# A change to a kernel

A Trainium2 kernel in Tile. Each change is traced through the code before it is run; then its result is given, and at the end why.

## The inputs

From the reference program:

~~~python
kernel_name = 'mk_seq_preln_d1_jaxref_r4_29c9e0'
_drawn_inputs = setup_inputs
def setup_inputs(seed: int=0):
    np.random.seed(seed)
    _w = jnp.asarray
    def _L0_attn_setup():
        import jax, jax.numpy as jnp
        import numpy as np
        NUM_HEADS = 16
        def _l2_normalize_complex(z):
            n = jnp.sqrt(jnp.sum(jnp.abs(z) ** 2, axis=-1, keepdims=True))
            return z / n
        key = jax.random.key(seed)
        k1, k2, k3, k4 = jax.random.split(key, 4)
        B, S, D = (4, 1024, 512)
        scale = 1.0 / np.sqrt(D)
        return {'x': jax.random.normal(k1, (B, S, D), dtype=jnp.float32), 'W_q': jax.random.normal(k2, (D, D), dtype=jnp.float32) * scale, 'W_kv': jax.random.normal(k3, (D, D), dtype=jnp.float32) * scale, 'W_o': jax.random.normal(k4, (D, D), dtype=jnp.float32) * scale}
    _L0_attn_in = _L0_attn_setup()
    def _L0_ffn_setup():
        import jax, jax.numpy as jnp
        import numpy as np
        B, S, H, I = (1, 64, 512, 1536)
        def _quantized_matmul(x, w, scale):
            wq = w.astype(jnp.float8_e4m3fn).astype(x.dtype)
            y = jnp.einsum('bsi,io->bso', x, wq)
            return y * scale
        key = jax.random.key(seed)
        ks = jax.random.split(key, 7)
        return {'x': jax.random.normal(ks[0], (B, S, H), dtype=jnp.float32), 'gate_w': jax.random.normal(ks[1], (H, I), dtype=jnp.float32) * 0.02, 'up_w': jax.random.normal(ks[2], (H, I), dtype=jnp.float32) * 0.02, 'down_w': jax.random.normal(ks[3], (I, H), dtype=jnp.float32) * 0.02, 'gate_scale': jax.random.uniform(ks[4], (I,), dtype=jnp.float32, minval=0.5, maxval=1.5), 'up_scale': jax.random.uniform(ks[5], (I,), dtype=jnp.float32, minval=0.5, maxval=1.5), 'down_scale': jax.random.uniform(ks[6], (H,), dtype=jnp.float32, minval=0.5, maxval=1.5)}
    _L0_ffn_in = _L0_ffn_setup()
    _d = {'L0_attn_x': _L0_attn_in['x'], 'L0_attn_W_q': _L0_attn_in['W_q'], 'L0_attn_W_kv': _L0_attn_in['W_kv'], 'L0_attn_W_o': _L0_attn_in['W_o'], 'L0_ffn_gate_w': _L0_ffn_in['gate_w'], 'L0_ffn_up_w': _L0_ffn_in['up_w'], 'L0_ffn_down_w': _L0_ffn_in['down_w'], 'L0_ffn_gate_scale': _L0_ffn_in['gate_scale'], 'L0_ffn_up_scale': _L0_ffn_in['up_scale'], 'L0_ffn_down_scale': _L0_ffn_in['down_scale']}
    _x0 = _d['L0_attn_x']
    _d['L0_attn_x'] = jax.random.normal(jax.random.fold_in(jax.random.key(seed), 1), (4, 512, 512), dtype=_x0.dtype)
    del _x0
    return _d
def setup_inputs(seed=0):
    import zlib
    import numpy as np
    out = dict(_drawn_inputs(seed))
    spreads = {}
    factors = {}
    for name, (base, spread) in spreads.items():
        noise = np.random.default_rng([zlib.crc32(name.encode()), seed]).standard_normal(out[name].shape)
        drawn = base * np.exp(spread * noise) if base else spread * noise
        out[name] = jnp.asarray(drawn.astype(out[name].dtype))
    for name, factor in factors.items():
        out[name] = (out[name] * factor).astype(out[name].dtype)
    return out
~~~

## The kernel

This version passes the check below.

~~~python
from contextlib import ExitStack
import concourse.bass as bass
import concourse.tile as tile
from concourse import mybir
from concourse._compat import with_exitstack
F32 = mybir.dt.float32
I32 = mybir.dt.int32
F32R = mybir.dt.float32r
AF = mybir.ActivationFunctionType
ALU = mybir.AluOpType
AX = mybir.AxisListType
PSUM = bass.MemoryType.PSUM
P = 128
HD = 32
HK = HD // 2
EPS = 1e-5
E4M3_MIN_NORMAL = 2.0**-6
E4M3_OVERFLOW = 464.0
ROUNDER = 1.5 * 2.0**20
DOWN = 2.0**-40
HUGE = 2.0**127
@with_exitstack
def tile_fft_attention_then_fp8_ffn(
    ctx: ExitStack,
    tc: tile.TileContext,
    x: bass.AP,
    w_q: bass.AP,
    w_kv: bass.AP,
    w_oT: bass.AP,
    gate_w: bass.AP,
    up_w: bass.AP,
    down_w: bass.AP,
    gate_scale: bass.AP,
    up_scale: bass.AP,
    down_scale: bass.AP,
    tables: bass.AP,
    out: bass.AP,
):
    nc = tc.nc
    B, S, D = x.shape
    FF = gate_w.shape[1]
    H = D // HD
    KC = D // P
    MC = FF // P
    TC = S // P
    NB = FF // S
    ctx.enter_context(tc.manual_schedule())
    const = ctx.enter_context(tc.tile_pool(name="const", bufs=1))
    big = ctx.enter_context(tc.tile_pool(name="big", bufs=6))
    work = ctx.enter_context(tc.tile_pool(name="work", bufs=2))
    ps = ctx.enter_context(tc.tile_pool(name="ps", bufs=2, space=PSUM))
    dram = ctx.enter_context(tc.tile_pool(name="dram", bufs=1, space=bass.MemoryType.DRAM))
    chunks = [(b, c) for b in range(B) for c in range(TC)]
    N = len(chunks)
    tab = const.tile([P, 4, P], F32, name="tab")
    nc.sync.dma_start(tab[:, :2, :], tables[:, :2, :])
    fwd, ident, inv, tri = (tab[:, i, :] for i in range(4))
    xt = {}
    def load_x(i):
        b, c = chunks[i]
        t = work.tile([P, D], F32, tag="x", name=f"x_{b}_{c}", bufs=6)
        nc.sync.dma_start(t, x[b, c * P : (c + 1) * P, :])
        xt[i] = t
    def big_tile(name, dtype=F32):
        return big.tile([P, KC, D], dtype, tag="big", name=name)
    raw = []
    for i, w in enumerate((w_q, w_kv, w_oT)):
        t = big_tile(f"raw{i}")
        for j in range(KC):
            nc.sync.dma_start(t[:, j, :], w[j * P : (j + 1) * P, :])
            if (i, j) == (0, 1):
                load_x(0)
        raw.append(t)
        if i == 0:
            load_x(1)
        elif i == 1:
            nc.sync.dma_start(tab[:, 2:, :], tables[:, 2:, :])
            load_x(2)
    gus = const.tile([P, 2, MC], F32, name="gus")
    dsc = const.tile([P, D], F32, name="dsc")
    nc.scalar.dma_start(gus[:, 0, :], gate_scale)
    nc.scalar.dma_start(gus[:, 1, :], up_scale)
    nc.scalar.dma_start(dsc, down_scale.partition_broadcast(P))
    over = const.tile([P, 1], F32, name="over")
    nc.gpsimd.memset(over, -E4M3_OVERFLOW * DOWN * HUGE)
    table = const.tile([P, 1], F32, name="table")
    nc.gpsimd.memset(table, 0.0)
    nc.scalar.activation(table, table, AF.Silu)
    nhalf = const.tile([P, H], F32, name="nhalf")
    nc.gpsimd.memset(nhalf, -0.5)
    tri_r = const.tile([P, P], F32R, name="tri_r")
    wg = const.tile([P, KC, FF], F32R, name="wg")
    wu = const.tile([P, KC, FF], F32R, name="wu")
    wd = const.tile([P, MC, D], F32R, name="wd")
    y_all = dram.tile([B, TC, P, D], F32, name="y_all")
    wq = big_tile("wq")
    wkv = big_tile("wkv")
    wo = big_tile("wo")
    def fold_in(w, r):
        pw = [ps.tile([P, D], F32, tag="acc", name=f"pw{i}", bufs=4) for i in range(KC)]
        for j in range(KC):
            for i in range(KC):
                nc.tensor.matmul(
                    pw[i][:, j * P : (j + 1) * P],
                    lhsT=r[:, j, i * P : (i + 1) * P],
                    rhs=fwd,
                    start=True,
                    stop=True,
                )
        for i in range(KC):
            (nc.scalar.copy, nc.vector.tensor_copy)[i % 2](w[:, i, :], pw[i])
    def fold_out(w, r):
        for j in range(KC):
            pw = ps.tile([P, D], F32, tag="acc", name="pw", bufs=4)
            nc.tensor.matmul(pw, lhsT=inv, rhs=r[:, j, :], start=True, stop=True)
            nc.scalar.copy(w[:, j, :], pw)
    U1 = 12
    QN = 1024
    QH = QN // D
    units = []
    for n in range(NB):
        for dst, src in ((wg, gate_w), (wu, up_w), (wd, down_w)):
            for k in range(0, KC, QH):
                if src is down_w:
                    to = dst[:, n * KC + k : n * KC + k + QH, :]
                else:
                    to = dst[:, k : k + QH, n * D : (n + 1) * D]
                units.append((to, src, n, k))
    staged = {}
    quant = {}
    def load_unit(u):
        _, src, n, k = units[u]
        if k == 0:
            t = big_tile("rawf")
            if src is down_w:
                rows = src[n * KC * P : (n + 1) * KC * P, :]
            else:
                rows = src[:, n * D : (n + 1) * D]
            nc.sync.dma_start(t, rows.rearrange("(k p) n -> p k n", p=P))
            staged[u] = staged[u + 1] = t
    def quant_abs(u):
        if u >= len(units):
            return
        k = units[u][3]
        w = staged[u][:, k : k + QH, :]
        a = work.tile([P, QH, D], F32, tag="qa", name=f"qa_{u}")
        nc.scalar.activation(a, w, AF.Abs, scale=DOWN)
        quant[u] = (w, a)
    def quant_step(u):
        if u not in quant:
            return
        w, a = quant[u]
        m = work.tile([P, QH, D], F32, tag="qm", name=f"qm_{u}", bufs=1)
        nc.vector.tensor_scalar(
            m.bitcast(I32), a.bitcast(I32), 0x7F800000, None, ALU.bitwise_and
        )
        if u < U1:
            nc.scalar.activation(a, a, AF.Identity, scale=HUGE, bias=over)
        else:
            nc.gpsimd.tensor_scalar(a, a, -E4M3_OVERFLOW * DOWN, HUGE, ALU.add, ALU.mult)
        quant[u] = (w, a, m)
    def quant_floor(u):
        if u in quant:
            _, a, m = quant[u]
            nc.vector.scalar_tensor_tensor(m, a, E4M3_MIN_NORMAL * DOWN, m, ALU.max, ALU.max)
    def quant_round(u, part=None):
        if u in quant:
            w, a, m = quant[u]
            if part != 1:
                nc.vector.scalar_tensor_tensor(a, m, ROUNDER / DOWN, w, ALU.mult, ALU.add)
            if part != 0:
                nc.vector.scalar_tensor_tensor(
                    units[u][0], m, -ROUNDER / DOWN, a, ALU.mult, ALU.add
                )
    def stats(src, name):
        st = work.tile([P, 6], F32, tag="st6", name=f"st_{name}", bufs=3)
        nc.vector.bn_stats(st, src)
        mv = work.tile([P, 2], F32, tag="mv", name=f"mv_{name}", bufs=5)
        nc.vector.bn_aggr(mv, st)
        rstd = work.tile([P, 1], F32, tag="rstd", name=f"rstd_{name}", bufs=5)
        nc.vector.tensor_scalar(rstd, mv[:, 1:2], EPS, None, ALU.add)
        nc.gpsimd.tensor_tensor(rstd, rstd, nhalf[:, 0:1], ALU.pow)
        return mv, rstd
    def normed(src, mv_rstd, name):
        mv, rstd = mv_rstd
        xn = work.tile([P, D], F32, tag="xn", name=f"xn_{name}", bufs=3)
        nc.vector.tensor_scalar(xn, src, mv[:, 0:1], rstd, ALU.subtract, ALU.mult)
        return xn
    def transpose(src, name):
        pt = ps.tile([P, KC, P], F32, tag="tp", name=f"pt_{name}")
        for k in range(KC):
            nc.tensor.transpose(pt[:, k, :], src[:, k * P : (k + 1) * P], ident)
        return pt
    def heads(t):
        return t.rearrange("p (h f) -> p h f", f=HD)
    st_x, xns, xnTs, pqs, sss, rns, qns, kns, carries, cums, qvs, qvTs, pos = (
        {} for _ in range(13)
    )
    def nm(i):
        return "%d_%d" % chunks[i]
    def x_stats(i):
        st_x[i] = stats(xt[i], f"a{nm(i)}")
    def x_norm(i):
        xns[i] = normed(xt[i], st_x.pop(i), f"a{nm(i)}")
    def x_transpose(i):
        pt = transpose(xns.pop(i), f"a{nm(i)}")
        xnTs[i] = work.tile([P, KC, P], F32, tag="T", name=f"xnT_{nm(i)}", bufs=3)
        nc.scalar.copy(xnTs[i], pt)
    def spectrum(i, j):
        if j == 1:
            pqs[i] = {}
        pq = ps.tile([P, D], F32, tag="acc", name=f"pq{j}_{nm(i)}", bufs=4)
        w = (wq, wkv)[j]
        for k in range(KC):
            nc.tensor.matmul(
                pq, lhsT=xnTs[i][:, k, :], rhs=w[:, k, :], start=k == 0, stop=k == KC - 1
            )
        pqs[i][j] = pq
    def squares(i, j):
        sq = work.tile([P, D], F32, tag="tmp", name=f"sq{j}_{nm(i)}")
        nc.scalar.activation(sq, pqs[i][j], AF.Square)
        ss = work.tile([P, H], F32, tag=f"ss{j}", name=f"ss{j}_{nm(i)}")
        nc.vector.tensor_reduce(ss, heads(sq), AX.X, ALU.add)
        sss[i, j] = ss
    def norms(i, j):
        rns[i, j] = work.tile([P, H], F32, tag=f"rn{j}", name=f"rn{j}_{nm(i)}")
        nc.gpsimd.tensor_tensor(rns[i, j], sss.pop((i, j)), nhalf, ALU.pow)
    def scaled(i, j, t):
        nc.vector.tensor_tensor(
            heads(t),
            heads(pqs[i][j]),
            rns[i, j].unsqueeze(2).to_broadcast([P, H, HD]),
            ALU.mult,
        )
    def k_scaled(i):
        kn = work.tile([P, D], F32, tag="kn", name=f"kn_{nm(i)}")
        scaled(i, 1, kn)
        if i in carries:
            row = carries.pop(i)
            nc.vector.tensor_tensor(kn[:1, :], kn[:1, :], row, ALU.add)
        kh = work.tile([P, D], F32R, tag="kh", name=f"kh_{nm(i)}", bufs=3)
        kl = work.tile([P, D], F32R, tag="kl", name=f"kl_{nm(i)}", bufs=3)
        nc.scalar.copy(kh, kn)
        kns[i] = (kn, kh, kl)
    def k_low(i):
        kn, kh, kl = kns[i]
        nc.vector.tensor_tensor(kl, kn, kh.bitcast(F32), ALU.subtract)
    def q_scaled(i):
        qns[i] = work.tile([P, D], F32, tag="qn", name=f"qn_{nm(i)}")
        scaled(i, 0, qns[i])
    def running(i):
        cum = ps.tile([P, D], F32, tag="b", name=f"cum_{nm(i)}")
        for n, v in enumerate(kns[i][1:]):
            nc.tensor.matmul(cum, lhsT=tri_r, rhs=v, start=n == 0, stop=n == 1)
        cums[i] = cum
    def carry(i):
        if chunks[i][1] + 1 < TC:
            end = work.tile([P, D], F32, tag="end", name=f"end_{nm(i)}")
            nc.scalar.copy(end[P - 32 :, :], cums[i][P - 32 :, :])
            row = work.tile([1, D], F32, tag="row", name=f"row_{nm(i)}")
            nc.scalar.dma_start(row, end[P - 1 :, :])
            carries[i + 1] = row
    def products(i):
        qn, cum = qns.pop(i), cums.pop(i)
        qv = work.tile([P, D], F32, tag="qv", name=f"qv_{nm(i)}")
        cross = work.tile([P, D], F32, tag="cross", name=f"cross_{nm(i)}", bufs=1)
        qh, ch, xh = heads(qn), heads(cum), heads(cross)
        nc.vector.tensor_tensor(qv, qn, cum, ALU.mult)
        nc.vector.tensor_tensor(xh[:, :, :HK], qh[:, :, :HK], ch[:, :, HK:], ALU.mult)
        nc.vector.tensor_tensor(xh[:, :, HK:], qh[:, :, HK:], ch[:, :, :HK], ALU.mult)
        qvs[i] = (qv, cross)
    def combined(i):
        qv, cross = qvs[i]
        vh, xh = heads(qv), heads(cross)
        nc.gpsimd.tensor_tensor(
            vh[:, :, 1:HK], vh[:, :, 1:HK], vh[:, :, HK + 1 :], ALU.subtract
        )
        nc.gpsimd.tensor_tensor(
            vh[:, :, HK + 1 :], xh[:, :, 1:HK], xh[:, :, HK + 1 :], ALU.add
        )
    def v_transpose(i):
        pt = transpose(qvs.pop(i)[0], f"v{nm(i)}")
        qvTs[i] = work.tile([P, KC, P], F32, tag="T", name=f"qvT_{nm(i)}", bufs=3)
        nc.scalar.copy(qvTs[i], pt)
    def project(i):
        po = ps.tile([P, D], F32, tag="b", name=f"po_{nm(i)}")
        qvT = qvTs.pop(i)
        for k in range(KC):
            nc.tensor.matmul(
                po, lhsT=qvT[:, k, :], rhs=wo[:, k, :], start=k == 0, stop=k == KC - 1
            )
        pos[i] = po
    def finish(i):
        b, c = chunks[i]
        y = xt.pop(i)
        nc.vector.tensor_tensor(y, pos.pop(i), y, ALU.add)
        nc.sync.dma_start(y_all[b, c], y)
    ys, yhs, yls, st_y = {}, {}, {}, {}
    def load_y(b):
        ys[b] = big_tile(f"ys_{b}")
        nc.sync.dma_start(ys[b], y_all[b].rearrange("c p d -> p c d"))
    def y_stats(b, c):
        st_y[b, c] = stats(ys[b][:, c, :], f"f{b}_{c}")
    def y_norm(b, c):
        if c == 0:
            yhs[b] = big_tile(f"yh_{b}", F32R)
            yls[b] = big_tile(f"yl_{b}", F32R)
        xns["y", b, c] = normed(ys[b][:, c, :], st_y.pop((b, c)), f"f{b}_{c}")
    def y_transpose(b, c):
        pt = transpose(xns.pop(("y", b, c)), f"f{b}_{c}")
        s = slice(c * P, (c + 1) * P)
        hi, lo = yhs[b][:, :, s], yls[b][:, :, s]
        nc.scalar.copy(hi, pt)
        nc.vector.tensor_tensor(lo, pt, hi.bitcast(F32), ALU.subtract)
    def ffn(b, on_pe, between, behind):
        yh, yl = yhs.pop(b), yls.pop(b)
        y = ys.pop(b)
        fused = {}
        pd = []
        for m in range(MC + 1):
            if m < MC:
                pgu = []
                for j, w in enumerate((wg, wu)):
                    p = ps.tile([P, S], F32, tag="b", name=f"gu{j}_{b}_{m}")
                    for k in range(KC):
                        for v in (yh, yl):
                            nc.tensor.matmul(
                                p,
                                lhsT=w[:, k, m * P : (m + 1) * P],
                                rhs=v[:, k, :],
                                start=k == 0 and v is yh,
                                stop=k == KC - 1 and v is yl,
                            )
                    pgu.append(p)
                    if j == 0:
                        on_pe(m, 0)
                g = work.tile([P, S], F32, tag="tmp", name=f"g_{b}_{m}")
                nc.scalar.activation(g, pgu[0], AF.Silu, scale=gus[:, 0, m : m + 1])
                f = work.tile([P, S], F32, tag="qn", name=f"f_{b}_{m}")
                nc.vector.scalar_tensor_tensor(
                    f, pgu[1], gus[:, 1, m : m + 1], g, ALU.mult, ALU.mult
                )
                fh = work.tile([P, S], F32R, tag="kh", name=f"fh_{b}_{m}", bufs=3)
                fl = work.tile([P, S], F32R, tag="kl", name=f"fl_{b}_{m}", bufs=3)
                nc.scalar.copy(fh, f)
                between(m)
                nc.vector.tensor_tensor(fl, f, fh.bitcast(F32), ALU.subtract)
                fused[m] = (fh, fl)
                on_pe(m, 1)
            last = b == B - 1
            if last and m == MC - 2:
                ready = []
            elif last and m == MC - 1:
                ready = [m - 2]
            elif last and m == MC:
                ready = [m - 2, m - 1]
            else:
                ready = [m - 1] if m > 0 else []
            for c in range(TC if ready else 0):
                if m == 1:
                    pd.append(ps.tile([P, D], F32, tag="acc", name=f"pd_{b}_{c}", bufs=4))
                for n in ready:
                    for v in fused[n]:
                        nc.tensor.matmul(
                            pd[c],
                            lhsT=v[:, c * P : (c + 1) * P],
                            rhs=wd[:, n, :],
                            start=n == 0 and v is fused[n][0],
                            stop=n == MC - 1 and v is fused[n][1],
                        )
            if m < MC:
                behind(m)
        for c in range(TC):
            o = work.tile([P, D], F32, tag="x", name=f"o_{b}_{c}", bufs=6)
            nc.vector.tensor_tensor(o, pd[c], dsc, ALU.mult)
            add = nc.vector if b == B - 1 and c % 2 else nc.gpsimd
            add.tensor_tensor(o, o, y[:, c, :], ALU.add)
            nc.sync.dma_start(out[b, c * P : (c + 1) * P, :], o)
    def pair(n):
        return range(2 * n, 2 * n + 2) if 0 <= n < TC // 2 else ()
    def at(f, i, *more):
        if 0 <= i < N:
            f(i, *more)
    x_stats(0)
    x_norm(0)
    fold_in(wq, raw[0])
    x_transpose(0)
    x_stats(1)
    x_norm(1)
    x_stats(2)
    fold_in(wkv, raw[1])
    nc.vector.tensor_copy(tri_r, tri)
    turn = [0] + list(range(2, U1 + 1))
    for i in range(N):
        u = turn.index(i) if i in turn else None
        at(spectrum, i, 1)
        if i == 0:
            load_unit(0)
            fold_out(wo, raw[2])
            squares(0, 1)
            quant_abs(0)
        if i == N - 6:
            load_y(0)
        at(finish, i - 3)
        at(load_x, i + 3)
        at(k_scaled, i - 1)
        if u:
            quant_step(u)
        at(k_low, i - 1)
        if i == 1:
            quant_floor(0)
            quant_round(0)
        at(x_norm, i + 2)
        if i > 0:
            squares(i, 1)
        at(norms, i, 1)
        at(x_transpose, i + 1)
        if i != 2:
            at(v_transpose, i - 2)
        for c in pair(i - (N - 4)):
            y_stats(0, c)
        at(q_scaled, i - 1)
        at(spectrum, i, 0)
        if i == 2:
            v_transpose(0)
        if u:
            quant_floor(u)
        squares(i, 0)
        for c in pair(i - (N - 2)):
            y_transpose(0, c)
        at(running, i - 1)
        at(carry, i - 1)
        for c in pair(i - (N - 3)):
            y_norm(0, c)
        at(products, i - 1)
        at(combined, i - 1)
        if u == 0:
            quant_step(0)
        norms(i, 0)
        at(x_stats, i + 3)
        if u:
            quant_round(u)
        if i + 1 in turn:
            u = turn.index(i + 1)
            load_unit(u)
            quant_abs(u)
        at(project, i - 2)
    for u in range(U1, len(units)):
        load_unit(u)
    finish(N - 3)
    k_scaled(N - 1)
    k_low(N - 1)
    q_scaled(N - 1)
    parts = []
    for u in range(U1, len(units)):
        parts += [(quant_step, u), (quant_floor, u), (quant_round, u, 0), (quant_round, u, 1)]
    def next_part():
        if parts:
            f, *of = parts.pop(0)
            if f is quant_step:
                quant_abs(of[0])
            f(*of)
    for b in range(B):
        def on_pe(m, part, b=b):
            if part == 0:
                if b == 0 and m < 2:
                    v_transpose(N - 2 + m)
                if b == 0 and m == 1:
                    finish(N - 2)
                return
            if b == 0 and m == 0:
                running(N - 1)
                products(N - 1)
                combined(N - 1)
                project(N - 2)
            if b + 1 < B and m >= MC - 2:
                for c in pair(m - (MC - 2)):
                    y_transpose(b + 1, c)
        def between(m, b=b):
            if b == 0 and m > 0:
                next_part()
        def behind(m, b=b):
            if b == 0:
                if m == 1:
                    project(N - 1)
                    finish(N - 1)
                for _ in range(2 if m > 0 else 1):
                    next_part()
            if b + 1 < B:
                if m == 4:
                    load_y(b + 1)
                for c in pair(m - (MC - 3)):
                    y_norm(b + 1, c)
                for c in pair(m - (MC - 4)):
                    y_stats(b + 1, c)
        ffn(b, on_pe, between, behind)
def _tables():
    import numpy as np
    n = np.arange(HD)[:, None]
    k = np.arange(1, HK)[None, :]
    a = 2.0 * np.pi * ((n * k) % HD) / HD
    one, alt = np.ones((HD, 1)), 1.0 - 2.0 * (n % 2)
    rt = 1.0 / np.sqrt(HD)
    fwd = np.concatenate([one * rt, np.cos(a) / 4, alt * rt, np.sin(a) / 4], axis=1)
    inv = np.concatenate([one, np.cos(a), alt, np.sin(a)], axis=1) / HD
    t = np.zeros((P, 4, P), np.float32)
    t[:, 0] = np.kron(np.eye(P // HD), fwd)
    t[:, 1] = np.eye(P)
    t[:, 2] = np.kron(np.eye(P // HD), inv)
    t[:, 3] = np.triu(np.ones((P, P)))
    return t
def kernel(**inputs):
    import numpy as np
    import concourse.bacc as bacc
    from concourse.bass_utils import run_bass_kernel_spmd
    def chunked(v):
        return np.ascontiguousarray(np.asarray(v).reshape(-1, P).T)
    given = {k: np.asarray(v) for k, v in inputs.items()}
    sent = {
        "x": given["L0_attn_x"],
        "w_q": given["L0_attn_W_q"],
        "w_kv": given["L0_attn_W_kv"],
        "w_oT": given["L0_attn_W_o"].T,
        "gate_w": given["L0_ffn_gate_w"],
        "up_w": given["L0_ffn_up_w"],
        "down_w": given["L0_ffn_down_w"],
        "gate_scale": chunked(given["L0_ffn_gate_scale"]),
        "up_scale": chunked(given["L0_ffn_up_scale"]),
        "down_scale": given["L0_ffn_down_scale"],
        "tables": _tables(),
    }
    nc = bacc.Bacc("TRN2", target_bir_lowering=False, num_devices=1)
    arrays, args = {}, []
    for name, a in sent.items():
        a = np.ascontiguousarray(a)
        arrays[f"in_{name}"] = a
        args.append(
            nc.dram_tensor(f"in_{name}", a.shape, mybir.dt.from_np(a.dtype), kind="ExternalInput").ap()
        )
    args.append(nc.dram_tensor("out_0", given["L0_attn_x"].shape, F32, kind="ExternalOutput").ap())
    with tile.TileContext(nc) as tc:
        tile_fft_attention_then_fp8_ffn(tc, *args)
    r = run_bass_kernel_spmd(nc, [arrays], core_ids=[0])
    return r.results[0]["out_0"]
~~~

## The check

Each version is built for the chip and then run in the instruction-level simulator with its race detector on. The run must end, and the outputs must be finite and agree with the reference within bounds. A version can fail by a data race, a semaphore race, a deadlock, NaN or inf, wrong values, a read of memory that it has not written, or a refusal by the build. The simulator fills memory that was never written with NaN and refuses most reads of bytes that still belong to an earlier tile. Tile gives a tile its slot at its first write; tiles of one tag take their slots in the order in which the code first writes them, while other ready work may be reordered; a deadlock over slots is found when the kernel is built. The race detector takes semaphore waits and drains, with what follows from them, as order. Queue order serves between TensorE's matmuls and transposes, except in the row-tile case below; on another engine it does not order a compute instruction's write after an earlier compute instruction's read, whatever the distance. It also counts as data races, when nothing orders them, two engines on one PSUM bank and 32-partition quadrant, reads included; two matmuls from different row tiles of one tiling mode into one bank and quadrant; and two Pool instructions in which different Q7 cores both read or both write the same 16 partitions, the cores being counted from each operand's start partition. A wait on an engine's compute instruction covers its earlier compute instructions. Most reads of SBUF or PSUM bytes last written under another tensor's name are refused, padding included.

## Change 1, to the kernel above

~~~diff
--- before.py
+++ after.py
@@ -24,6 +24,7 @@
     ctx: ExitStack,
     tc: tile.TileContext,
     x: bass.AP,
+    xT: bass.AP,
     w_q: bass.AP,
     w_kv: bass.AP,
     w_oT: bass.AP,
@@ -55,7 +56,10 @@
     tab = const.tile([P, 4, P], F32, name="tab")
     nc.sync.dma_start(tab[:, :2, :], tables[:, :2, :])
     fwd, ident, inv, tri = (tab[:, i, :] for i in range(4))
-    xt = {}
+    xt, xTs = {}, {}
+    def load_xT(i):
+        xTs[i] = work.tile([P, KC, P], F32, tag="xT", name=f"xT_{i}", bufs=4)
+        nc.sync.dma_start(xTs[i], xT[i])
     def load_x(i):
         b, c = chunks[i]
         t = work.tile([P, D], F32, tag="x", name=f"x_{b}_{c}", bufs=6)
@@ -64,18 +68,18 @@
     def big_tile(name, dtype=F32):
         return big.tile([P, KC, D], dtype, tag="big", name=name)
     raw = []
-    for i, w in enumerate((w_q, w_kv, w_oT)):
+    for i, w in enumerate((w_kv, w_q, w_oT)):
         t = big_tile(f"raw{i}")
         for j in range(KC):
             nc.sync.dma_start(t[:, j, :], w[j * P : (j + 1) * P, :])
-            if (i, j) == (0, 1):
-                load_x(0)
+            if (i, j) == (0, 0):
+                nc.sync.dma_start(tab, tables)
         raw.append(t)
-        if i == 0:
-            load_x(1)
-        elif i == 1:
-            nc.sync.dma_start(tab[:, 2:, :], tables[:, 2:, :])
-            load_x(2)
+        if i < 2:
+            load_xT(i)
+            load_x(i)
+    load_xT(2)
+    load_x(2)
     gus = const.tile([P, 2, MC], F32, name="gus")
     dsc = const.tile([P, D], F32, name="dsc")
     nc.scalar.dma_start(gus[:, 0, :], gate_scale)
@@ -93,11 +97,19 @@
     wu = const.tile([P, KC, FF], F32R, name="wu")
     wd = const.tile([P, MC, D], F32R, name="wd")
     y_all = dram.tile([B, TC, P, D], F32, name="y_all")
+    wkv = big_tile("wkv")
     wq = big_tile("wq")
-    wkv = big_tile("wkv")
     wo = big_tile("wo")
+    def centered(r, j):
+        t = r[:, j, :]
+        st = work.tile([P, 6], F32, tag="st6", name=f"st_w{j}", bufs=3)
+        nc.vector.bn_stats(st, t)
+        mv = work.tile([P, 2], F32, tag="mv", name=f"mv_w{j}", bufs=5)
+        nc.vector.bn_aggr(mv, st)
+        nc.vector.tensor_scalar(t, t, mv[:, 0:1], None, ALU.subtract)
     def fold_in(w, r):
-        pw = [ps.tile([P, D], F32, tag="acc", name=f"pw{i}", bufs=4) for i in range(KC)]
+        pw = [ps.tile([P, D], F32, tag="acc", name=f"pw{i}", bufs=4) for i in range(KC - 1)]
+        pw.append(ps.tile([P, D], F32, tag="b", name=f"pw{KC - 1}"))
         for j in range(KC):
             for i in range(KC):
                 nc.tensor.matmul(
@@ -193,19 +205,13 @@
         return pt
     def heads(t):
         return t.rearrange("p (h f) -> p h f", f=HD)
-    st_x, xns, xnTs, pqs, sss, rns, qns, kns, carries, cums, qvs, qvTs, pos = (
-        {} for _ in range(13)
+    st_x, xns, pqs, sss, rns, qns, kns, carries, cums, qvs, qvTs, pos = (
+        {} for _ in range(12)
     )
     def nm(i):
         return "%d_%d" % chunks[i]
     def x_stats(i):
         st_x[i] = stats(xt[i], f"a{nm(i)}")
-    def x_norm(i):
-        xns[i] = normed(xt[i], st_x.pop(i), f"a{nm(i)}")
-    def x_transpose(i):
-        pt = transpose(xns.pop(i), f"a{nm(i)}")
-        xnTs[i] = work.tile([P, KC, P], F32, tag="T", name=f"xnT_{nm(i)}", bufs=3)
-        nc.scalar.copy(xnTs[i], pt)
     def spectrum(i, j):
         if j == 1:
             pqs[i] = {}
@@ -213,12 +219,12 @@
         w = (wq, wkv)[j]
         for k in range(KC):
             nc.tensor.matmul(
-                pq, lhsT=xnTs[i][:, k, :], rhs=w[:, k, :], start=k == 0, stop=k == KC - 1
+                pq, lhsT=xTs[i][:, k, :], rhs=w[:, k, :], start=k == 0, stop=k == KC - 1
             )
         pqs[i][j] = pq
     def squares(i, j):
         sq = work.tile([P, D], F32, tag="tmp", name=f"sq{j}_{nm(i)}")
-        nc.scalar.activation(sq, pqs[i][j], AF.Square)
+        nc.scalar.activation(sq, pqs[i][j], AF.Square, scale=st_x[i][1])
         ss = work.tile([P, H], F32, tag=f"ss{j}", name=f"ss{j}_{nm(i)}")
         nc.vector.tensor_reduce(ss, heads(sq), AX.X, ALU.add)
         sss[i, j] = ss
@@ -226,10 +232,12 @@
         rns[i, j] = work.tile([P, H], F32, tag=f"rn{j}", name=f"rn{j}_{nm(i)}")
         nc.gpsimd.tensor_tensor(rns[i, j], sss.pop((i, j)), nhalf, ALU.pow)
     def scaled(i, j, t):
-        nc.vector.tensor_tensor(
+        nc.vector.scalar_tensor_tensor(
             heads(t),
             heads(pqs[i][j]),
+            st_x[i][1],
             rns[i, j].unsqueeze(2).to_broadcast([P, H, HD]),
+            ALU.mult,
             ALU.mult,
         )
     def k_scaled(i):
@@ -280,7 +288,7 @@
         )
     def v_transpose(i):
         pt = transpose(qvs.pop(i)[0], f"v{nm(i)}")
-        qvTs[i] = work.tile([P, KC, P], F32, tag="T", name=f"qvT_{nm(i)}", bufs=3)
+        qvTs[i] = work.tile([P, KC, P], F32, tag="qvT", name=f"qvT_{nm(i)}")
         nc.scalar.copy(qvTs[i], pt)
     def project(i):
         po = ps.tile([P, D], F32, tag="b", name=f"po_{nm(i)}")
@@ -381,14 +389,14 @@
     def at(f, i, *more):
         if 0 <= i < N:
             f(i, *more)
+    for j in range(KC):
+        centered(raw[0], j)
+    fold_in(wkv, raw[0])
     x_stats(0)
-    x_norm(0)
-    fold_in(wq, raw[0])
-    x_transpose(0)
+    for j in range(KC):
+        centered(raw[1], j)
     x_stats(1)
-    x_norm(1)
     x_stats(2)
-    fold_in(wkv, raw[1])
     nc.vector.tensor_copy(tri_r, tri)
     turn = [0] + list(range(2, U1 + 1))
     for i in range(N):
@@ -396,12 +404,13 @@
         at(spectrum, i, 1)
         if i == 0:
             load_unit(0)
-            fold_out(wo, raw[2])
             squares(0, 1)
+            fold_in(wq, raw[1])
             quant_abs(0)
         if i == N - 6:
             load_y(0)
         at(finish, i - 3)
+        at(load_xT, i + 3)
         at(load_x, i + 3)
         at(k_scaled, i - 1)
         if u:
@@ -410,17 +419,17 @@
         if i == 1:
             quant_floor(0)
             quant_round(0)
-        at(x_norm, i + 2)
         if i > 0:
             squares(i, 1)
         at(norms, i, 1)
-        at(x_transpose, i + 1)
         if i != 2:
             at(v_transpose, i - 2)
         for c in pair(i - (N - 4)):
             y_stats(0, c)
         at(q_scaled, i - 1)
         at(spectrum, i, 0)
+        if i == 0:
+            fold_out(wo, raw[2])
         if i == 2:
             v_transpose(0)
         if u:
@@ -513,11 +522,14 @@
     import numpy as np
     import concourse.bacc as bacc
     from concourse.bass_utils import run_bass_kernel_spmd
+    def turned(v):
+        return np.asarray(v).reshape(-1, P, v.shape[-1] // P, P).transpose(0, 3, 2, 1)
     def chunked(v):
         return np.ascontiguousarray(np.asarray(v).reshape(-1, P).T)
     given = {k: np.asarray(v) for k, v in inputs.items()}
     sent = {
         "x": given["L0_attn_x"],
+        "xT": turned(given["L0_attn_x"]),
         "w_q": given["L0_attn_W_q"],
         "w_kv": given["L0_attn_W_kv"],
         "w_oT": given["L0_attn_W_o"].T,
~~~

### Trace

1. The hunks, in order.
   - A new DRAM input `xT`.
   - `load_xT` with tag `xT`, 4 slots of [128,4,128] fp32.
   - The raw load order becomes kv, q, o, and `tab` is loaded a second time in full.
   - The `wkv`/`wq` tile objects swap.
   - `centered` subtracts a per-partition mean from a raw weight in place (tags `st6`, `mv`).
   - `fold_in` puts its fourth tile in PSUM tag `b`.
   - `x_norm` and `x_transpose` go, and `spectrum` reads `xTs`.
   - `squares` and `scaled` read `st_x[i][1]`.
   - `qvT` gets its own tag with 2 slots.
   - The preamble and iteration 0 are reordered.
   - The host adds `turned`.

2. Host layout. `turned` turns (4,512,512) into (16,128,4,128) and transposes it to (16, feature, k, token). `xT[i]` is therefore [128,4,128], with token last. `lhsT=xTs[i][:, k, :]` contracts features k·128+p against `w[:, k, :]`. Chunk i = 4b+c matches the reshape, and the order of `sent` matches the signature. No mismatch.

3. Does `centered` take the mean along the right axis? `fold_in` computes `lhsT=r[:, j, i*P:(i+1)*P]` with `rhs=fwd`, so r's partitions are output features and its free axis is input features. (x−mean·1)W needs each output's mean over the inputs removed, which is the free-axis mean that `bn_stats` gives. The rstd factor returns in `squares` as `scale=st_x[i][1]` and in `scaled` as the pointer scalar. The algebra holds.

4. Operands. `scalar_tensor_tensor` has one PSUM tensor input (`pqs`), an SBUF broadcast, and an fp32 [P,1] scalar. That respects the Trainium skill's PSUM page, which allows a VectorE instruction at most one PSUM tensor input. Everything starts at partition 0. The activation's `scale` may be a [128,1] pointer, as the ScalarE page states. Legal.

5. `tab` is written by two DMAs, first columns :2 and then all of it. Every reader comes later in the code, and Tile tracks the write-after-write. Closed.

6. SBUF in bytes per partition.
   - const: 3·24576 + 2048 + 2048 + 512 = 78336, plus 224 of small tiles (96+32+32+64).
   - big: 6·8192 = 49152.
   - work, large tiles: x 12288, xT 8192, qa 8192, qm 4096, xn 6144, qvT 4096, tmp 4096, kn 4096, kh 6144, kl 6144, qn 4096, end 4096, row 4096, qv 4096, cross 2048 = 81920.
   - work, small tiles: st6 96, mv 160, rstd 160, ss/rn 512 = 928.
   
   The total is 210560 against about 208 KiB. It fits with about 2,300 to spare.

7. PSUM. Tags acc 4 + tp 2 + b 2 = 8 banks. `fold_in(wkv)` uses three acc and one b. `pq1` of chunk 0 holds one acc, then `fold_in(wq)` takes the other three and the other b. After that `pq0` holds a second acc, and `fold_out` cycles through two, each freed by its scalar copy. Enough.

8. Big tag. First writes run raw0, raw1, raw2, wkv, rawf(0), wq, then wo, which takes raw0's slot once `fold_in(wkv)` has read it. That reader is earlier in the code. Closed.

9. Tag `xT`, 4 slots. At iteration i `load_xT(i+3)` joins i, i+1 and i+2, since `spectrum(i,0)` still needs i. That is exactly four, and chunk i−1 was last read in iteration i−1. At i=0 chunk 3 takes the fourth slot. Tag `qvT`: `v_transpose(i-2)` is read by `project(i-2)` in the same iteration, so two slots suffice.

10. Tag `rstd` keeps `bufs=5`, but its life is longer. Before, `x_norm(i+2)` was the last reader of a chunk's rstd. Now `q_scaled(i-1)` in iteration i reads `st_x[i-1][1]`, so chunk c's rstd lives until iteration c+1. First trips: chunks 0, 1, 2 are written in the preamble. At the end of i=0, chunk 3 makes four. At the end of i=1, `q_scaled(0)` has run, so 1, 2, 3 and 4 are live. Middle trip i=7: before `x_stats(10)`, chunks 7, 8, 9 are live, then four. Does the tail stay within five?

11. N = 16, so `pair(i-(N-4))` first fires at i=12 with c = 0, 1. Entering i=12, rstds 11, 12, 13 and 14 are live, because `x_stats(14)` ran at the end of i=11. `k_scaled(11)` has run, but `q_scaled(11)` has not: the text has `y_stats(0, c)` first and `at(q_scaled, i - 1)` after it. `y_stats(0,0)` takes the fifth slot; its own reader `y_norm(0,0)` is in iteration 13. `y_stats(0,1)` asks for a sixth. The oldest holder is chunk 11, which is released only after `q_scaled(11)`.

12. Could that reader run anyway? The first write of the new rstd is a VectorE `tensor_scalar`, and `q_scaled(11)` is a VectorE `scalar_tensor_tensor` placed after it. The kernel enters `tc.manual_schedule()`, so the written order is taken as each engine's order. VectorE then waits at the write for a release that its own later instruction must give, a cycle. The other four holders (12, 13, 14 and y 0,0) are all read later too, so none can free a slot.

13. Would free reordering rescue it? `q_scaled(11)` depends only on `pqs`, `rns`, the already written `st_x[11][1]` and a `qn` slot, so a reordering scheduler could lift it. Pressure returns at the end of i=12, where `x_stats(15)` meets 12, 13, 14, y00 and y01 live, again a sixth. Under the written order nothing closes either case.

14. Tag `mv` does not share this: for chunks its last read is the rstd computation, and only the y tiles hold theirs until `y_norm`. The weights' `mv` tiles are freed by their own subtraction.

15. Weighing. Layout, algebra, space, PSUM and the other tags hold. The longer-lived rstd needs six slots out of five at iteration 12, with the releasing read behind the waiting write on one engine. The forecast is a slot deadlock found at build. The remaining doubt is whether the order is really held as written.

Verdict before the run: it deadlocks (chance of passing: 10 in 100).

### Result

The version deadlocked.

~~~text
DeadlockException: Deadlock detected!
Tile rstd_f0_1_1168 (needed by I-1169, InstTensorScalarPtr from kernel.py::193) is waiting for a slot of tag 'rstd' of pool 'work' (bufs=5); all of that tag's slots are held by rstd_a2_3_872, rstd_a3_0_951, rstd_a3_1_1031, rstd_a3_2_1111, rstd_f0_0_1161.
If the tiles on a line above must be live at the same time, raise bufs= for their tag or give some of them another tag.
  line 553, in kernel: with tile.TileContext(nc) as tc:
~~~

## Trying a fix

Steps 11 and 12 found it: `rstd_f0_1` waits while `rstd_a2_3`, which `q_scaled(11)` must release, is held. Their six is not the peak: iteration 13 writes `rstd_f0_2` and `rstd_f0_3` beside chunks 12 to 15 and `rstd_f0_0`, `rstd_f0_1`. With the written order kept, the repair must supply eight slots.

~~~diff
--- before.py
+++ after.py
@@ -190,5 +190,5 @@
         mv = work.tile([P, 2], F32, tag="mv", name=f"mv_{name}", bufs=5)
         nc.vector.bn_aggr(mv, st)
-        rstd = work.tile([P, 1], F32, tag="rstd", name=f"rstd_{name}", bufs=5)
+        rstd = work.tile([P, 1], F32, tag="rstd", name=f"rstd_{name}", bufs=8)
         nc.vector.tensor_scalar(rstd, mv[:, 1:2], EPS, None, ALU.add)
         nc.gpsimd.tensor_tensor(rstd, rstd, nhalf[:, 0:1], ALU.pow)
~~~

Eight slots hold chunks 12 to 15 and all four `y` tiles in iteration 13; afterwards `q_scaled(12)` and the first `y_norm` pair only free slots. In the feed-forward part at most four are live. Three more padded slots cost 96 bytes per partition of the about 2,300 spare. Tag `mv` peaks within five, since the chunks release it early. What remains is a fault later in the schedule, or in the run, that the deadlock hid; none was found by count. Chance of passing: 90 in 100.

The patched version passed the check.

The pass confirms that eight slots suffice for `rstd` and that no second fault hid behind the deadlock for this check; the patched version was not run on a chip. Raising `bufs` cures the fault for the check, adds no order and gives up no part of the change, only 96 bytes per partition. The run does not show that eight is the least that passes; that rests on the count. The code shows no other tag in need of the same repair.

## Why change 1 failed

The deciding rule is in the check's text: a tile takes its slot at its first write, and tiles of one tag are first written in code order. A write that waits for a slot whose releasing read comes later on its own engine closes a cycle where that engine keeps the written order and no other slot of the tag can come free.

The kernel before the change was protected by `x_norm`. In trips 12 and 13 it read the newest chunk's rstd before `y_stats` drew from the tag, so at most the four y tiles were held together.

On a chip. The build stops while the instructions are being ordered, so no program exists and nothing reaches a chip.

The trace in hindsight. The forecast was right, and steps 10 to 12 decided it; the holders named there match the message.

Step 13 looked on to the end of trip 12 but stopped at six and missed the peak of eight in trip 13. It also did not show that a reordering scheduler would fail. Step 12 took the effect of `tc.manual_schedule()` as an assumption; the result bears out that the releasing read was not lifted.

The patched version keeps the rest of change 1, and its pass settles the doubts on layout, algebra, space and PSUM tags for the check.

To carry over. When a change moves the last read of a tile to a later stage, recount the live tiles of its tag at every trip, above all where a second phase starts drawing from the same tag before the first phase's releasing read.
